# Filler matmuls that keep TensorE busy ahead of four phases, and a later slot for the key-norm products in the projection pipeline

A Trainium2 kernel in raw Bass, reviewed for correctness before it was run.

## The reference

~~~python
import numpy as np
import jax
import jax.numpy as jnp
def _softmax(x, axis=-1):
    return jax.nn.softmax(x, axis=axis)
def _gelu(x):
    return jax.nn.gelu(x, approximate=True)
def _silu(x):
    return jax.nn.silu(x)
def _sigmoid(x):
    return jax.nn.sigmoid(x)
def _layernorm(x, axis=-1, eps=1e-05):
    m = jnp.mean(x, axis=axis, keepdims=True)
    v = jnp.var(x, axis=axis, keepdims=True)
    return (x - m) / jnp.sqrt(v + eps)
def _scatter_add(tgt, idx, src, axis=0):
    return tgt.at[idx].add(src)
def _segment_sum(src, seg, n):
    return jax.ops.segment_sum(src, seg, n)
kernel_name = 'mk_vit_tower_d2_tok_img256_r4_9a2f83'
def setup_inputs(seed: int=0):
    np.random.seed(seed)
    _w = jnp.asarray
    def _rec_inputs():
        import jax
        import jax.numpy as jnp
        _rk = jax.random.key(seed)
        x = -7.10856e-05 + 0.999911 * jax.random.normal(jax.random.fold_in(_rk, 1), (4, 64, 128, 64), jnp.float32)
        return x
    x = _rec_inputs()
    def _L0_tok_setup():
        import jax, jax.numpy as jnp
        import numpy as np
        PATCH_LEN = 16
        STRIDE = 8
        PAD = 8
        key = jax.random.key(seed)
        k1, k2 = jax.random.split(key)
        x = jax.random.normal(k1, (32, 64, 128, 64), dtype=jnp.float32)
        in_feat = 64 * (PATCH_LEN // 2 + 1) * 2
        W = jax.random.normal(k2, (64, in_feat), dtype=jnp.float32) * 0.02
        return {'x': x, 'W': W}
    _L0_tok_all = _L0_tok_setup()
    _L0_tok_in = {k: v for k, v in _L0_tok_all.items() if k in ('W',)}
    del _L0_tok_all
    def _L0_attn_setup():
        import jax, jax.numpy as jnp
        import numpy as np
        import math
        B, T, D_MODEL = (1, 512, 64)
        N_Q, N_KV = (16, 1)
        D_HEAD = D_MODEL // N_KV
        QPG = N_Q // N_KV
        ROPE_BASE = 10000.0
        WINDOW = 128
        EPS = 1.1920929e-07
        NEG = -1e+30
        def _rope(x, base=ROPE_BASE):
            t, d = (x.shape[-2], x.shape[-1])
            freqs = base ** (-2.0 * jnp.arange(d // 2, dtype=jnp.float32) / d)
            theta = jnp.arange(t, dtype=jnp.float32)[:, None] * freqs[None, :]
            cos, sin = (jnp.cos(theta), jnp.sin(theta))
            x1, x2 = (x[..., 0::2], x[..., 1::2])
            r1 = x1 * cos - x2 * sin
            r2 = x1 * sin + x2 * cos
            return jnp.stack([r1, r2], axis=-1).reshape(x.shape)
        def _rmsnorm(x, w):
            return x * jax.lax.rsqrt(jnp.mean(x * x, axis=-1, keepdims=True) + EPS) * w
        key = jax.random.key(seed)
        k0, k1, k2, k3 = jax.random.split(key, 4)
        x = jax.random.normal(k0, (B, T, D_MODEL), dtype=jnp.float32)
        wq = jax.random.normal(k1, (QPG * N_KV * D_HEAD, D_MODEL), dtype=jnp.float32) * 0.02
        wkv = jax.random.normal(k2, (2 * D_HEAD * N_KV, D_MODEL), dtype=jnp.float32) * 0.02
        wo = jax.random.normal(k3, (D_MODEL, D_HEAD * N_Q * N_KV), dtype=jnp.float32) * 0.02
        q_norm_w = jnp.ones((D_HEAD,), dtype=jnp.float32)
        k_norm_w = jnp.ones((D_HEAD,), dtype=jnp.float32)
        return {'x': x, 'wq': wq, 'wkv': wkv, 'wo': wo, 'q_norm_w': q_norm_w, 'k_norm_w': k_norm_w}
    _L0_attn_all = _L0_attn_setup()
    _L0_attn_in = {k: v for k, v in _L0_attn_all.items() if k in ('wq', 'wkv', 'wo', 'q_norm_w', 'k_norm_w')}
    del _L0_attn_all
    def _L0_ffn_setup():
        import jax, jax.numpy as jnp
        import numpy as np
        NUM_EXPERTS = 8
        TOP_K = 2
        B, S, D = (8, 2048, 64)
        def _moe(tokens, router_w, w1, b1, w2, b2):
            N = tokens.shape[0]
            E = router_w.shape[0]
            logits = tokens.astype(jnp.float32) @ router_w.astype(jnp.float32).T
            probs = jax.nn.softmax(logits, axis=-1)
            rw, re = jax.lax.top_k(probs, TOP_K)
            if TOP_K > 1:
                rw = rw / jnp.maximum(rw.sum(-1, keepdims=True), 1e-12)
            rw = rw.astype(tokens.dtype)
            combine = jnp.zeros((N, E), tokens.dtype).at[jnp.arange(N)[:, None], re].set(rw)
            out = tokens
            for e in range(E):
                h = jax.nn.gelu(tokens @ w1[e] + b1[e], approximate=False)
                y = h @ w2[e] + b2[e]
                out = out + combine[:, e:e + 1] * y
            return out
        key = jax.random.key(seed)
        ks = jax.random.split(key, 4)
        scale = 1.0 / np.sqrt(D).astype(np.float32)
        return {'input_embeddings': jax.random.normal(ks[0], (B, S, D), jnp.float32), 'router_w': jax.random.normal(ks[1], (NUM_EXPERTS, D), jnp.float32) * scale, 'w1': jax.random.normal(ks[2], (NUM_EXPERTS, D, D), jnp.float32) * scale, 'b1': jnp.zeros((NUM_EXPERTS, D), jnp.float32), 'w2': jax.random.normal(ks[3], (NUM_EXPERTS, D, D), jnp.float32) * scale, 'b2': jnp.zeros((NUM_EXPERTS, D), jnp.float32)}
    _L0_ffn_all = _L0_ffn_setup()
    _L0_ffn_in = {k: v for k, v in _L0_ffn_all.items() if k in ('router_w', 'w1', 'b1', 'w2', 'b2')}
    del _L0_ffn_all
    def _L1_attn_setup():
        import jax, jax.numpy as jnp
        import numpy as np
        BN_EPS = 1e-05
        key = jax.random.key(seed)
        ks = jax.random.split(key, 12)
        B, N, d_e, d_a = (16, 512, 64, 64)
        s_e = 1.0 / np.sqrt(d_e)
        return {'x': jax.random.normal(ks[0], (B, N, d_e), dtype=jnp.float32), 'Wq': jax.random.uniform(ks[1], (d_e, d_a), jnp.float32, -s_e, s_e), 'bq': jax.random.uniform(ks[2], (d_a,), jnp.float32, -s_e, s_e), 'Wk': jax.random.uniform(ks[3], (d_e, d_a), jnp.float32, -s_e, s_e), 'bk': jax.random.uniform(ks[4], (d_a,), jnp.float32, -s_e, s_e), 'Wv': jax.random.uniform(ks[5], (d_e, d_e), jnp.float32, -s_e, s_e), 'bv': jax.random.uniform(ks[6], (d_e,), jnp.float32, -s_e, s_e), 'Wl': jax.random.uniform(ks[7], (d_e, d_e), jnp.float32, -s_e, s_e), 'bl': jax.random.uniform(ks[8], (d_e,), jnp.float32, -s_e, s_e), 'gamma': jnp.ones((d_e,), jnp.float32), 'beta': jnp.zeros((d_e,), jnp.float32)}
    _L1_attn_all = _L1_attn_setup()
    _L1_attn_in = {k: v for k, v in _L1_attn_all.items() if k in ('Wq', 'bq', 'Wk', 'bk', 'Wv', 'bv', 'Wl', 'bl', 'gamma', 'beta')}
    del _L1_attn_all
    def _L1_ffn_setup():
        import math
        import jax, jax.numpy as jnp
        import numpy as np
        CAPACITY_FACTOR = 1.25
        key = jax.random.key(seed)
        ks = jax.random.split(key, 5)
        B, L, D, F, E = (8, 2048, 64, 256, 8)
        h = jax.random.normal(ks[0], (B, L, D), dtype=jnp.float32)
        gate_w = jax.random.normal(ks[1], (D, E), dtype=jnp.float32) * 0.02
        gate_b = jnp.zeros((E,), dtype=jnp.float32)
        w1 = jax.random.normal(ks[2], (E, D, F), dtype=jnp.float32) * (1.0 / math.sqrt(D))
        b1 = jnp.zeros((E, F), dtype=jnp.float32)
        w2 = jax.random.normal(ks[3], (E, F, D), dtype=jnp.float32) * (1.0 / math.sqrt(F))
        b2 = jnp.zeros((E, D), dtype=jnp.float32)
        return {'h': h, 'gate_w': gate_w, 'gate_b': gate_b, 'w1': w1, 'b1': b1, 'w2': w2, 'b2': b2}
    _L1_ffn_all = _L1_ffn_setup()
    _L1_ffn_in = {k: v for k, v in _L1_ffn_all.items() if k in ('gate_w', 'gate_b', 'w1', 'b1', 'w2', 'b2')}
    del _L1_ffn_all
    return {'x': x, 'L0_tok_W': _L0_tok_in['W'], 'L0_attn_wq': _L0_attn_in['wq'], 'L0_attn_wkv': _L0_attn_in['wkv'], 'L0_attn_wo': _L0_attn_in['wo'], 'L0_attn_q_norm_w': _L0_attn_in['q_norm_w'], 'L0_attn_k_norm_w': _L0_attn_in['k_norm_w'], 'L0_ffn_router_w': _L0_ffn_in['router_w'], 'L0_ffn_w1': _L0_ffn_in['w1'], 'L0_ffn_b1': _L0_ffn_in['b1'], 'L0_ffn_w2': _L0_ffn_in['w2'], 'L0_ffn_b2': _L0_ffn_in['b2'], 'L1_attn_Wq': _L1_attn_in['Wq'], 'L1_attn_bq': _L1_attn_in['bq'], 'L1_attn_Wk': _L1_attn_in['Wk'], 'L1_attn_bk': _L1_attn_in['bk'], 'L1_attn_Wv': _L1_attn_in['Wv'], 'L1_attn_bv': _L1_attn_in['bv'], 'L1_attn_Wl': _L1_attn_in['Wl'], 'L1_attn_bl': _L1_attn_in['bl'], 'L1_attn_gamma': _L1_attn_in['gamma'], 'L1_attn_beta': _L1_attn_in['beta'], 'L1_ffn_gate_w': _L1_ffn_in['gate_w'], 'L1_ffn_gate_b': _L1_ffn_in['gate_b'], 'L1_ffn_w1': _L1_ffn_in['w1'], 'L1_ffn_b1': _L1_ffn_in['b1'], 'L1_ffn_w2': _L1_ffn_in['w2'], 'L1_ffn_b2': _L1_ffn_in['b2']}
def reference(x, L0_tok_W, L0_attn_wq, L0_attn_wkv, L0_attn_wo, L0_attn_q_norm_w, L0_attn_k_norm_w, L0_ffn_router_w, L0_ffn_w1, L0_ffn_b1, L0_ffn_w2, L0_ffn_b2, L1_attn_Wq, L1_attn_bq, L1_attn_Wk, L1_attn_bk, L1_attn_Wv, L1_attn_bv, L1_attn_Wl, L1_attn_bl, L1_attn_gamma, L1_attn_beta, L1_ffn_gate_w, L1_ffn_gate_b, L1_ffn_w1, L1_ffn_b1, L1_ffn_w2, L1_ffn_b2):
    import jax
    import jax.numpy as jnp
    def _L0_tok_ref(x, W):
        import jax, jax.numpy as jnp
        import numpy as np
        PATCH_LEN = 16
        STRIDE = 8
        PAD = 8
        B, C, T, V = x.shape
        xp = jnp.pad(x, ((0, 0), (0, 0), (0, PAD), (0, 0)), mode='edge')
        Tp = T + PAD
        N = (Tp - PATCH_LEN) // STRIDE + 1
        idx = jnp.arange(N)[:, None] * STRIDE + jnp.arange(PATCH_LEN)[None, :]
        patches = xp[:, :, idx, :]
        patches = jnp.transpose(patches, (0, 4, 2, 3, 1))
        xf = jnp.fft.rfft(patches, axis=-2, norm='ortho')
        F = xf.shape[-2]
        x_real = xf.real.reshape(B, V, N, F * C)
        x_imag = xf.imag.reshape(B, V, N, F * C)
        x_emb = jnp.concatenate([x_real, x_imag], axis=-1)
        x_emb = x_emb @ W.T
        return x_emb.reshape(B, V * N, -1)
    def _L0_attn_ref(x, wq, wkv, wo, q_norm_w, k_norm_w):
        import jax, jax.numpy as jnp
        import numpy as np
        import math
        B, T, D_MODEL = (1, 512, 64)
        N_Q, N_KV = (16, 1)
        D_HEAD = D_MODEL // N_KV
        QPG = N_Q // N_KV
        ROPE_BASE = 10000.0
        WINDOW = 128
        EPS = 1.1920929e-07
        NEG = -1e+30
        def _rope(x, base=ROPE_BASE):
            t, d = (x.shape[-2], x.shape[-1])
            freqs = base ** (-2.0 * jnp.arange(d // 2, dtype=jnp.float32) / d)
            theta = jnp.arange(t, dtype=jnp.float32)[:, None] * freqs[None, :]
            cos, sin = (jnp.cos(theta), jnp.sin(theta))
            x1, x2 = (x[..., 0::2], x[..., 1::2])
            r1 = x1 * cos - x2 * sin
            r2 = x1 * sin + x2 * cos
            return jnp.stack([r1, r2], axis=-1).reshape(x.shape)
        def _rmsnorm(x, w):
            return x * jax.lax.rsqrt(jnp.mean(x * x, axis=-1, keepdims=True) + EPS) * w
        Bx, Tx, C = x.shape
        q = x @ wq.T
        kv = x @ wkv.T
        k, v = (kv[..., :N_KV * D_HEAD], kv[..., N_KV * D_HEAD:])
        q = q.reshape(Bx, Tx, QPG, N_KV, D_HEAD).transpose(0, 2, 3, 1, 4)
        k = k.reshape(Bx, Tx, 1, N_KV, D_HEAD).transpose(0, 2, 3, 1, 4)
        v = v.reshape(Bx, Tx, 1, N_KV, D_HEAD).transpose(0, 2, 3, 1, 4)
        q = _rmsnorm(_rope(q), q_norm_w)
        k = _rmsnorm(_rope(k), k_norm_w)
        rows = jnp.arange(Tx)[:, None]
        cols = jnp.arange(Tx)[None, :]
        mask = (cols <= rows) & (rows - cols <= WINDOW)
        scale = 1.0 / math.sqrt(D_HEAD)
        scores = jnp.einsum('bqgtd,bqgsd->bqgts', q, k) * scale
        scores = jnp.where(mask[None, None, None], scores, NEG)
        attn = jax.nn.softmax(scores, axis=-1)
        out = jnp.einsum('bqgts,bqgsd->bqgtd', attn, v)
        out = out.transpose(0, 3, 1, 2, 4).reshape(Bx, Tx, QPG * N_KV * D_HEAD)
        return out @ wo.T
    def _L0_ffn_ref(input_embeddings, router_w, w1, b1, w2, b2):
        import jax, jax.numpy as jnp
        import numpy as np
        NUM_EXPERTS = 8
        TOP_K = 2
        B, S, D = (8, 2048, 64)
        def _moe(tokens, router_w, w1, b1, w2, b2):
            N = tokens.shape[0]
            E = router_w.shape[0]
            logits = tokens.astype(jnp.float32) @ router_w.astype(jnp.float32).T
            probs = jax.nn.softmax(logits, axis=-1)
            rw, re = jax.lax.top_k(probs, TOP_K)
            if TOP_K > 1:
                rw = rw / jnp.maximum(rw.sum(-1, keepdims=True), 1e-12)
            rw = rw.astype(tokens.dtype)
            combine = jnp.zeros((N, E), tokens.dtype).at[jnp.arange(N)[:, None], re].set(rw)
            out = tokens
            for e in range(E):
                h = jax.nn.gelu(tokens @ w1[e] + b1[e], approximate=False)
                y = h @ w2[e] + b2[e]
                out = out + combine[:, e:e + 1] * y
            return out
        b, s, d = input_embeddings.shape
        tokens = input_embeddings.reshape(b * s, d)
        return _moe(tokens, router_w, w1, b1, w2, b2).reshape(b, s, d)
    def _L1_attn_ref(x, Wq, bq, Wk, bk, Wv, bv, Wl, bl, gamma, beta):
        import jax, jax.numpy as jnp
        import numpy as np
        BN_EPS = 1e-05
        q = x @ Wq + bq
        k = x @ Wk + bk
        v = x @ Wv + bv
        d_a = q.shape[-1]
        score = jnp.einsum('bnd,bmd->bnm', q, k) / jnp.asarray(d_a, q.dtype)
        score = jax.nn.softmax(score, axis=2)
        attn = jnp.einsum('bnm,bmd->bnd', score, v)
        h = attn @ Wl + bl
        mean = jnp.mean(h, axis=(0, 1))
        var = jnp.mean((h - mean) ** 2, axis=(0, 1))
        y = jax.nn.relu((h - mean) * jax.lax.rsqrt(var + BN_EPS) * gamma + beta)
        return y + x
    def _L1_ffn_ref(h, gate_w, gate_b, w1, b1, w2, b2):
        import math
        import jax, jax.numpy as jnp
        import numpy as np
        CAPACITY_FACTOR = 1.25
        B, L, D = h.shape
        E = gate_w.shape[1]
        T = B * L
        C = max(1, math.ceil(CAPACITY_FACTOR * T / E))
        x = h.reshape(T, D)
        logits = x @ gate_w + gate_b
        probs = jax.nn.softmax(logits, axis=-1)
        idx = jnp.argmax(probs, axis=-1)
        prb = jnp.take_along_axis(probs, idx[:, None], axis=1)[:, 0]
        one_hot = jax.nn.one_hot(idx, E, dtype=jnp.float32)
        pos = (jnp.cumsum(one_hot, axis=0) * one_hot).sum(-1).astype(jnp.int32) - 1
        kept = pos < C
        pos_safe = jnp.where(kept, pos, C)
        buf = jnp.zeros((E, C, D), dtype=h.dtype).at[idx, pos_safe].set(x, mode='drop')
        hmid = jax.nn.relu(jnp.einsum('ecd,edf->ecf', buf, w1) + b1[:, None, :])
        ybuf = jnp.einsum('ecf,efd->ecd', hmid, w2) + b2[:, None, :]
        pos_g = jnp.minimum(pos, C - 1)
        y_tok = ybuf[idx, pos_g] * (prb * kept)[:, None]
        y = y_tok.reshape(B, L, D)
        y = jnp.nan_to_num(y, nan=0.0, posinf=10000.0, neginf=-10000.0)
        return y
    h = _L0_tok_ref(x, L0_tok_W)
    h = h + _L0_attn_ref(_layernorm(h, axis=-1), L0_attn_wq, L0_attn_wkv, L0_attn_wo, L0_attn_q_norm_w, L0_attn_k_norm_w)
    h = h + _L0_ffn_ref(_layernorm(h, axis=-1), L0_ffn_router_w, L0_ffn_w1, L0_ffn_b1, L0_ffn_w2, L0_ffn_b2)
    h = h + _L1_attn_ref(_layernorm(h, axis=-1), L1_attn_Wq, L1_attn_bq, L1_attn_Wk, L1_attn_bk, L1_attn_Wv, L1_attn_bv, L1_attn_Wl, L1_attn_bl, L1_attn_gamma, L1_attn_beta)
    h = h + _L1_ffn_ref(_layernorm(h, axis=-1), L1_ffn_gate_w, L1_ffn_gate_b, L1_ffn_w1, L1_ffn_b1, L1_ffn_w2, L1_ffn_b2)
    return h
_drawn_inputs = setup_inputs
def setup_inputs(seed=0):
    import zlib
    import numpy as np
    out = dict(_drawn_inputs(seed))
    spreads = {'L0_attn_q_norm_w': (1.0, 0.6),
     'L0_attn_k_norm_w': (1.0, 0.6),
     'L0_ffn_b1': (0.0, 0.1),
     'L0_ffn_b2': (0.0, 0.1),
     'L1_attn_gamma': (1.0, 0.2),
     'L1_attn_beta': (0.0, 0.1),
     'L1_ffn_gate_b': (0.0, 0.1),
     'L1_ffn_b1': (0.0, 0.8),
     'L1_ffn_b2': (0.0, 0.8)}
    factors = {'L1_attn_bq': 34.736, 'L1_attn_bk': 64.0, 'L1_attn_bv': 64.0, 'L1_attn_bl': 64.0}
    for name, (base, spread) in spreads.items():
        noise = np.random.default_rng([zlib.crc32(name.encode()), seed]).standard_normal(out[name].shape)
        drawn = base * np.exp(spread * noise) if base else spread * noise
        out[name] = jnp.asarray(drawn.astype(out[name].dtype))
    for name, factor in factors.items():
        out[name] = (out[name] * factor).astype(out[name].dtype)
    return out
~~~

## The kernel before

This version passed the check below.

Parts that the change does not touch are left out, as marked.

~~~python
from contextlib import ExitStack
import numpy as np
import concourse.bass as bass
from concourse import mybir
F32 = mybir.dt.float32
BF16 = mybir.dt.bfloat16
I32 = mybir.dt.int32
U32 = mybir.dt.uint32
ALU = mybir.AluOpType
ACT = mybir.ActivationFunctionType
X = mybir.AxisListType.X
P = 128
IMAGES, CH, T, V = 4, 64, 128, 64
D = 64
PATCH, STRIDE = 16, 8
NPATCH = T // STRIDE
SEQ = V * NPATCH
TILES = SEQ // P
ALLT = IMAGES * TILES
FREQ = PATCH // 2 + 1
HEADS = 16
PAIRS = HEADS // 2
WINDOW = 128
CHUNK = 32
CHUNKS = SEQ // CHUNK
SPAN = WINDOW + CHUNK
EARLY = WINDOW // CHUNK
NQ = 4
E = 8
F1 = 256
FCH = E * F1 // P
GROUP_TILES = 4
GROUPS = ALLT // GROUP_TILES
GT = GROUP_TILES * P
CAPACITY = -(-5 * IMAGES * SEQ // (4 * E))
LN_EPS = 1e-5
BN_EPS = 1e-5
RMS_EPS = 1.1920929e-07
HUGE = 3.4028235e38
HALF = 512
Q_COLS, K_COLS, MOE_COLS, Q1_COLS = 0, 2 * PAIRS * P, 2 * (PAIRS + 1) * P, 2 * (PAIRS + 1) * P + E * D
K1_COLS = Q1_COLS + P
PROJ = K1_COLS + P
FFN_COLS = FCH * P + E
SLOT_TILES = E * CAPACITY // P
HALF_TILES = SLOT_TILES // 2
SLOT_ROWS = CAPACITY // SLOT_TILES
CHUNKS_X = HALF_TILES // 4
PER_EXPERT = CAPACITY // P
class Chain:
    def __init__(self, engine, sem):
        self.engine, self.sem, self.n = engine, sem, 0
    def step(self, ins):
        self.n += 1
        ins.then_inc(self.sem, 1)
        self.engine.wait_ge(self.sem, self.n)
def program(nc, inp, out, sent_rows, answered_rows):
    with ExitStack() as ctx:
        def sb(name, shape, dt=F32):
            return ctx.enter_context(nc.sbuf_tensor(name, shape, dt))
        def sem(name):
            return ctx.enter_context(nc.semaphore(name))
        ps = ctx.enter_context(nc.psum_tensor("ps", [P, 8, HALF], F32))
        bank = [ps[:, i, :] for i in range(8)]
        shapes = {k: (list(v.shape), v.dtype) for k, v in inp.items()}
        loaded = ["ident", "dft", "rope_cos", "rope_sin", "lower", "first_weight",
                  "tok_w", "by_head", "wv0", "wo0", "router", "moe_b1", "moe_w2", "wvT1", "wl1", "proj_w"]
        big1 = sb("big1", [P, PAIRS, SEQ])
        big2 = sb("big2", [P, PAIRS, SEQ])
        early = ("ident", "wvT1", "wl1", "moe_w2")
        aside = ("tok_w", "moe_w2")
        sbuf = {k: sb("s_" + k, *shapes[k]) for k in loaded if k not in aside}
# ... lines 73 to 75 left out
        moe_b2_rows = big2[:, 0, P + E // 2 * D:P + E // 2 * D + E * D]
        proj_w = sbuf["proj_w"]
        moe_w2 = sb("moe_w2", [P, E // 2, D])
        row_of_t_rows = big2[:, 0, 0:P]
        window_mask_rows = big2[:, 1, 0:(EARLY + 1) * SPAN].rearrange("p (v k) -> p v k", k=SPAN)
        row_of_t = sb("row_of_t", [P, P], BF16)
        window_mask = sb("window_mask", [P, EARLY + 1, SPAN], BF16)
        ident, lower = sbuf["ident"], sbuf["lower"]
        qn, kn, wqk = sb("qn", [P, 1]), sb("kn", [P, 1]), sb("wqk", [P, 1])
        bq, bk = sb("bq", [P, 1]), sb("bk", [P, 1])
# ... lines 86 to 96 left out
        xb = sb("xb", [P, STRIDE, SEQ])
        xflat = xb[:].rearrange("p r s -> p (r s)")
        taken = 0
        def from_xb(n, dt=F32):
            nonlocal taken
            taken += n
            ap = xflat[:, taken - n:taken]
            return ap if dt == F32 else ap.bitcast(dt)
        ffn_w = from_xb(FFN_COLS)
# ... lines 106 to 117 left out
        st = sb("st", [P, 8, TILES])
        xT = sb("xT", [P, HALF])
        qT = big1[:].rearrange("p a n -> p (a n)").rearrange("p (c a t) -> p c a t", a=PAIRS, t=CHUNK)
        sq = big2[:].rearrange("p a n -> p (a n)").rearrange("p (c a t) -> p c a t", a=PAIRS, t=CHUNK)
        oT = big2
        work = sb("work", [P, 4 * HALF])
        prod = xflat[:, 3 * SEQ:7 * SEQ].rearrange("p (a c n) -> p a c n", a=2, c=2)
        probs = work[:, 0:3 * NQ * SPAN].rearrange("p (a q k) -> p a q k", a=3, q=NQ)
        rq = sb("rq", [P, CHUNKS, 2, 2])
# ... lines 127 to 133 left out
        tmp, moe = vrem[:, 0:TILES, :], vrem[:, TILES:2 * TILES, :]
        turned = sb("turned", [P, 2 * HALF])
        pT = sb("pT", [P, 2, (NQ + 1) * P])
        values = xflat[:, 3 * SEQ // 2:2 * SEQ].rearrange("p (i d) -> p i d", d=D)
        k_turned = xflat[:, 2 * SEQ:3 * SEQ]
        outT = work[:, 2 * HALF:3 * HALF]
        tokensT = turned[:, 0:HALF]
        k_squares = turned[:]
        diag = turned[:]
# ... lines 143 to 159 left out
        S = sems
        late = [k for k in loaded if k not in early and k not in ("tok_w", "dft")]
        LATER = 16 * (len(late) + 5)
# ... lines 163 to 202 left out
        def both_products(banks, cols):
            for w in range(2):
                ins = nc.tensor.matmul(bank[banks + w][:], proj_w[half_rows(w), cols], xT[half_rows(w), :], start=True,
                                       stop=True)
            return ins
        def both_banks(first):
            return ps[:, first:first + 2, :].rearrange("p a n -> p (a n)")
        def turn_normed(pe, at):
            pe.wait_ge(S["xn_ready"], 1)
            for j in range(TILES // 2):
                ins = nc.tensor.transpose(bank[at + j // 2][:, P * (j % 2):P * (j % 2) + P], xn[:, j].rearrange("p w d -> p (w d)"), ident[:])
                if j % 2:
                    ins.then_inc(S["xT_psum"], 1)
        def turned_scalar(a, at):
            a.wait_ge(S["xT_psum"], 1)
            nc.scalar.activation(xT[:, 0:HALF // 2], bank[at][:, 0:HALF // 2], ACT.Copy)
        def turned_vector(v, at):
            v.wait_ge(S["xT_psum"], 2)
            v.tensor_copy(xT[:, HALF // 2:], bank[at + 1][:, 0:HALF // 2])
        def setup(block):
            @block.sync
# ... lines 224 to 252 left out
            def _(v):
# ... lines 254 to 263 left out
                for k in range(3):
                    ins = v.tensor_tensor(part_of[:, k:k + 1], ident[:, k:k + 1], ident[:, D + k:D + k + 1], ALU.add)
                ch.step(ins)
                ch.step(v.tensor_reduce(part_of[:, 3:4], part_of[:, 0:3], X, ALU.add))
                v.tensor_scalar(part_rows[:], zeros[:], part_of[:, 3:4], None, ALU.add)
                room = big2[:, 6:8, :].rearrange("p a n -> p (a n)")
                split_bias(v, ch, moe_b2_rows, moe_b2[:], room[:, 0:E * D // 2].bitcast(BF16),
                           room[:, E * D:E * D + E * D // 2].bitcast(BF16), room[:, 2 * E * D:3 * E * D])
                v.tensor_tensor(both_halves[:], ident[:, 0:D], ident[:, D:P], ALU.add)
                for half in range(2):
                    r = slice(D * half, D * half + CHUNK)
# ... lines 275 to 296 left out
                for r in range(2):
                    ins = nc.tensor.matmul(bank[1][half_rows(r), D:2 * D], sbuf["wvT1"][:], sbuf["wl1"][:], start=True,
                                           stop=True)
                ins.then_inc(S["proj_done"], 1)
                pe.wait_ge(S["xn_ready"], 1)
                pe.wait_ge(S["x_loaded"], 16)
                for r in range(STRIDE):
                    ins = token_products(r)
                ins.then_inc(S["prod_done"], 1)
            @block.scalar
            def _(a):
                load_x(nc.scalar, 0, S["x_loaded"])
                a.wait_ge(S["prod_done"], 1)
                nc.scalar.activation(tokensT, bank[5][:], ACT.Copy)
        def load_x(sp, b, s):
            sp.dma_start(xb[:], inp["x"][bass.ds(b, 1)].rearrange("b p r s -> (b p) r s")).then_inc(s, 16)
        def token_products(r):
            for w in range(2):
                ins = nc.tensor.matmul(bank[5][D * w:D * w + D, :], weff[:, r, :], xb[:, r, w * HALF:(w + 1) * HALF],
                                       start=(r == 0), stop=(r == STRIDE - 1))
            return ins
        def turn_halves(src, done):
            for j in range(TILES // 2):
                ins = nc.tensor.transpose(bank[3][:, P * j:P * j + P], src[:, P * j:P * j + P], ident[:])
            ins.then_inc(done, 1)
        def tokens(block):
            @block.tensor
            def _(pe):
                turn_halves(tokensT, S["tok_done"])
                turn_normed(pe, 1)
            @block.scalar
            def _(a):
                a.wait_ge(S["tok_done"], 1)
                nc.scalar.activation(h[:].rearrange("p (w j) d -> p j w d", w=2),
                                     bank[3][:].rearrange("p (j w d) -> p j w d", w=2, d=D), ACT.Copy).then_inc(S["h_ready"], 1)
                turned_scalar(a, 1)
            @block.vector
            def _(v):
                ch = Chain(v, S["dve_chain"])
                v.wait_ge(S["h_ready"], 1)
                layernorm(v, ch, h[:], xn_in_order, tmp, moe, st, TILES)
                turned_vector(v, 1)
        PAIR_ORDER = (PAIRS, *range(PAIRS))
        UNITS = 2 * len(PAIR_ORDER)
        K_SUMS, K_VALUES, K_NORMS = 3, 4, 6
        Q_SUMS = (12, 20)
        ROPE = (sbuf["rope_cos"], sbuf["rope_sin"])
        def project(block):
            @block.tensor
            def _(pe):
                def k_sums():
                    pe.wait_ge(S["square_done"], 1)
                    for i in range(TILES):
                        ins = nc.tensor.matmul(bank[7][:, i:i + 1], k_squares[:, P * i:P * i + P],
                                               sbuf["by_head"][:, 0:1], start=True, stop=True)
                    ins.then_inc(S["v_psum"], 1)
                def token_values():
                    pe.wait_ge(S["v_dve"], 1)
                    for j in range(TILES // 2):
                        for w in range(2):
                            ins = nc.tensor.matmul(bank[6 + w][:, D * j:D * j + D], xT[half_rows(w), P * j:P * j + P],
                                                   sbuf["wv0"][half_rows(w), :], start=True, stop=True)
                    ins.then_inc(S["v_psum"], 1)
                def k_norms():
                    pe.wait_ge(S["v_act"], 1)
                    pe.wait_ge(S["k_root"], 1)
                    for w in range(2):
                        ins = nc.tensor.matmul(bank[6 + w][:], ones[:], diag[:, w * HALF:(w + 1) * HALF], start=True,
                                               stop=True)
                    ins.then_inc(S["v_psum"], 1)
                def q_sums(hh):
                    pe.wait_ge(S["square_done"], 5 + 4 * hh)
                    if hh == 0:
                        pe.wait_ge(S["v_dve"], 2)
# ... lines 371 to 379 left out
                for s in range(Q_SUMS[1] + 1):
                    if s < UNITS:
# ... lines 382 to 386 left out
                        both_products(2 * (s % 3), slice(first, first + P)).then_inc(S["proj_done"], 1)
                    if s == K_SUMS:
                        k_sums()
                    if s == K_VALUES:
                        token_values()
                    if s == K_NORMS:
                        k_norms()
                    if s in Q_SUMS:
                        q_sums(Q_SUMS.index(s))
            @block.scalar
            def _(a):
                for u, pair in enumerate(PAIR_ORDER):
# ... lines 399 to 403 left out
                    else:
                        nc.scalar.activation(k_squares, src, ACT.Square).then_inc(S["square_done"], 1)
                    if 2 * u == K_VALUES:
                        a.wait_ge(S["v_psum"], 2)
                        nc.scalar.activation(values.rearrange("p (w n) d -> p w (n d)", w=2), ps[:, 6:8, 0:HALF // 2],
                                             ACT.Copy).then_inc(S["v_act"], 1)
            @block.sync
# ... lines 411 to 424 left out
                                     values[CHUNK * s:CHUNK * s + CHUNK, :, :]).then_inc(S["x_loaded"], 16)
                        n += 1
                sp.wait_ge(S["x_loaded"], 16 * n)
            @block.vector
            def _(v):
                ch = Chain(v, S["dve_chain"])
                def q_sums(hh):
                    for w in range(2):
                        v.wait_ge(S["ssq_done"], 2 * hh + w + 1)
                        ch.step(v.transpose(sums_turned, bank[6 + w][:]))
                        v.sem_inc(S["q_root"], 1)
                        ch.step(v.tensor_scalar(rq[:, w * CHUNKS // 2:(w + 1) * CHUNKS // 2, :, hh],
                                                sums_turned.rearrange("p (c e) -> p c e", e=32)[:, :, 0:2], D * RMS_EPS,
                                                None, ALU.add))
                v.wait_ge(later_sem, LATER)
                for s in range(UNITS):
                    u, c = divmod(s, 2)
                    v.wait_ge(S["proj_done"], s + 1)
                    if u >= 2:
                        v.wait_ge(S["rot_done"], u - 1)
                    v.tensor_tensor(prod[:, u % 2, c, :], both_banks(2 * (s % 3)), ROPE[c][:],
                                    ALU.mult).then_inc(S["prod_done"], 1)
                    if s == K_SUMS:
                        v.wait_ge(S["v_psum"], 1)
                        ch.step(v.tensor_scalar(rk[:], bank[7][:, 0:TILES], D * RMS_EPS, None, ALU.add))
                        v.sem_inc(S["v_dve"], 1)
                        one_over_root(v, ch, rk[:], rk[:])
                        v.tensor_tensor(diag[:].rearrange("p (i k) -> p i k", k=P), rows(ident[:], TILES), bc(rk[:], P),
                                        ALU.mult).then_inc(S["k_root"], 1)
                    if s == K_NORMS:
                        v.wait_ge(S["v_psum"], 3)
                        v.scalar_tensor_tensor(out=kT[:, WINDOW:], in0=k_turned, scalar=wqk[:, 0:1], in1=both_banks(6),
                                               op0=ALU.mult, op1=ALU.mult).then_inc(S["v_dve"], 1)
                    if s == Q_SUMS[0]:
                        q_sums(0)
                q_sums(1)
                one_over_root(v, ch, rqflat, rqflat)
            @block.gpsimd
            def _(g):
                g.memset(vwin[:, 0:NQ, :], 0.0).then_inc(S["set_ready"], 1)
                for u, pair in enumerate(PAIR_ORDER):
                    g.wait_ge(S["prod_done"], 2 * u + 2)
                    dst, first, second = k_turned, prod[:, u % 2, 0, :], prod[:, u % 2, 1, :]
                    if pair < PAIRS:
                        dst = qT[:, :, pair, :]
                        first, second = (z.rearrange("p (c t) -> p c t", t=CHUNK) for z in (first, second))
                    g.tensor_tensor(dst, first, second, ALU.add).then_inc(S["rot_done"], 1)
        def windowed(block, b):
            @block.sync
            def _(sp):
                load_x(sp, b + 1, S["x_loaded"])
                sp.wait_ge(S["x_loaded"], 16)
            def s_banks(c):
                return slice(2 * (c % 2), 2 * (c % 2) + 2)
            def row_max(c):
                return ps[:, s_banks(c), HALF - 2:HALF]
            @block.tensor
            def _(pe):
                def scores(c):
# ... lines 484 to 503 left out
                def turn(c):
# ... lines 505 to 507 left out
                    for q in range(NQ + 1):
                        for r in range(2):
                            src = probs[half_rows(r), c % 3, q, 0:P] if q < NQ else own[half_rows(r), c % 2, :]
                            ins = nc.tensor.transpose(bank[4 + r][:, D * q:D * q + D], src, ident[half_rows(r), half_rows(r)])
                    ins.then_inc(S["transposed"], 1)
                def values(c):
# ... lines 514 to 537 left out
                for p in range(PAIRS):
                    for w in range(2):
                        ins = nc.tensor.matmul(bank[0][D * w:D * w + D, :], sbuf["wo0"][:, p, :],
                                               oT[:, p, w * HALF:(w + 1) * HALF], start=(p == 0), stop=(p == PAIRS - 1))
                ins.then_inc(S["proj_done"], 1)
                pe.wait_ge(S["x_loaded"], 16)
# ... lines 544 to 628 left out
        hT = big2_flat.rearrange("p (b k n) -> p b k n", b=2, k=E // 2)
        yw = xflat[:, 0:4 * E * D].rearrange("p (a e d) -> p a e d", a=4, e=E)
        halves_sum = xflat[:, 2 * SEQ:2 * SEQ + ALLT * D].rearrange("p (i s d) -> p s i d", s=2, d=D)
        quarters_sum = xflat[:, 4 * SEQ:4 * SEQ + 2 * ALLT * D].rearrange("p (i s d) -> p s i d", s=4, d=D)
        of_round = [slice(ALLT // 2 * k, ALLT // 2 * (k + 1)) for k in range(2)]
        def tiles_of(b):
            return slice(TILES * b, TILES * b + TILES)
        def normalize(v, ch):
            for at in of_round:
                ch.step(v.tensor_reduce(sn[0][:, at], res[:, at, :], X, ALU.add))
                ch.step(v.tensor_scalar(sn[1][:, at], sn[0][:, at], 1.0 / D, None, ALU.mult))
                v.tensor_tensor(hl[:, at, :], res[:, at, :], bc(sn[1][:, at], D), ALU.subtract).then_inc(S["high_done"], 1)
            for k, at in enumerate(of_round):
                v.wait_ge(S["rest_done"], k + 1)
                ins = v.tensor_reduce(sn[2][:, at], squared[:, at, :], X, ALU.add)
            ch.step(ins)
            ch.step(v.tensor_scalar(sn[3], sn[2], 1.0 / D, LN_EPS, ALU.mult, ALU.add))
            one_over_root(v, ch, sn[4], sn[3])
            for b in range(IMAGES):
                at = tiles_of(b)
                v.tensor_tensor(normed_in_order[:, b], hl[:, at, :].rearrange("p (w j) d -> p w j d", w=2),
                                bc(sn[4][:, at], D).rearrange("p (w j) d -> p w j d", w=2),
                                ALU.mult).then_inc(S["xn_ready"], 1)
        def add_normed(g):
            g.wait_ge(S["xn_ready"], IMAGES)
            for b in range(IMAGES):
                by_half = res[:, tiles_of(b), :].rearrange("p (w j) d -> p w j d", w=2)
                g.tensor_tensor(by_half, by_half, normed_in_order[:, b], ALU.add).then_inc(S["set_ready"], 1)
        def squares_of(a):
            for k, at in enumerate(of_round):
                a.wait_ge(S["high_done"], k + 1)
                nc.scalar.activation(squared[:, at, :], hl[:, at, :], ACT.Square).then_inc(S["rest_done"], 1)
        def turn_image(pe, b, at):
            pe.wait_ge(S["xn_ready"], b + 1)
            for j in range(TILES // 2):
                ins = nc.tensor.transpose(bank[at][:, P * j:P * j + P], normed_pairs[:, b, j], ident[:])
            ins.then_inc(S["xT_psum"], 1)
        def keep_turned(a, b, at):
            a.wait_ge(S["xT_psum"], b + 1)
            nc.scalar.activation(turned_all[:, b], bank[at][:], ACT.Copy).then_inc(S["xT_act"], 1)
        def image_products(banks, cols, b):
            for w in range(2):
                ins = nc.tensor.matmul(bank[banks + w][:], proj_w[half_rows(w), cols], turned_all[half_rows(w), b],
                                       start=True, stop=True)
            return ins
        def experts(block):
            comb = lg[7]
            @block.tensor
            def _(pe):
                for b in range(IMAGES):
                    turn_image(pe, b, b)
                for b in range(IMAGES):
                    pe.wait_ge(S["xT_act"], b + 1)
                    for j in range(TILES // 2):
                        for w in range(2):
                            col = E * (TILES // 2 * b + j)
                            ins = nc.tensor.matmul(bank[6 + w][:, col:col + E], turned_all[half_rows(w), b, P * j:P * j + P],
                                                   sbuf["router"][half_rows(w), :], start=True, stop=True)
                ins.then_inc(S["tok_done"], 1)
                def hidden(n):
                    b, k = divmod(n, E // 2)
                    if n >= 2:
                        pe.wait_ge(S["exp_done"], n - 2 + 2)
                    image_products(2 * (n % 2), slice(MOE_COLS + P * k, MOE_COLS + P * k + P), b).then_inc(S["proj_done"], 1)
                def outputs(i):
                    b, t = divmod(i, TILES)
                    if i == 0:
                        pe.wait_ge(S["h_ready"], 1)
                    if t == 0:
                        pe.wait_ge(S["exp_done"], 1 + E // 2 * (b + 1))
                    if i >= 2:
                        pe.wait_ge(S["prod_done"], i - 1)
                    at = 4 + 2 * (i % 2)
                    for r in range(2):
                        nc.tensor.matmul(bank[at + r][:, 0:HALF // 2], part_rows[half_rows(r)],
                                         moe_b2[half_rows(r)].rearrange("p (k r d) -> p r k d", r=2, d=D)[:, r],
                                         start=True, stop=True, skip_group_check=True)
                    for k in range(E // 2):
                        for r in range(2):
                            ins = nc.tensor.matmul(bank[at + r][:, D * k:D * k + D],
                                                   hT[half_rows(r), b % 2, k, P * t:P * t + P], moe_w2[half_rows(r), k, :],
                                                   start=False, stop=True, skip_group_check=True)
# ... lines 711 to 733 left out
            def _(v):
# ... lines 735 to 765 left out
                for i in range(ALLT):
# ... lines 767 to 769 left out
                    if i >= 4:
                        v.wait_ge(S["scaled"], i - 3)
                    at = 4 + 2 * (i % 2)
                    gate = comb[:, ALLT // 2 * w + TILES // 2 * b + j, :].rearrange("p (k r) -> p r k", r=2)
                    v.tensor_tensor(yw[:, i % 4].rearrange("p (r k) d -> p r k d", r=2),
                                    ps[:, at:at + 2, 0:HALF // 2].rearrange("p r (k d) -> p r k d", d=D),
                                    gate.unsqueeze(3).to_broadcast([P, 2, E // 2, D]),
                                    ALU.mult).then_inc(S["prod_done"], 1)
# ... lines 778 to 789 left out
                    else:
                        ch.step(g.tensor_tensor(yw[:, i % 4, 0:4, :], yw[:, i % 4, 0:4, :], yw[:, i % 4, 4:8, :], ALU.add))
                        g.tensor_tensor(halves_sum[:, :, i // 2, :], yw[:, i % 4, 0:2, :], yw[:, i % 4, 2:4, :],
                                        ALU.add).then_inc(S["scaled"], 1)
        qT1 = big1_flat[:, 2 * ALLT * D:4 * ALLT * D].rearrange("p (b n) -> p b n", b=IMAGES)
        kT1 = xflat[:, 0:4 * SEQ].rearrange("p (b n) -> p b n", b=IMAGES)
        v1 = xflat[:, 4 * SEQ:6 * SEQ].rearrange("p (i d) -> p i d", d=D)
        p1 = big2[:, 0:2, :]
        pT1 = big2[:, 2:4, :]
        oT1 = big2[:, 4, 0:2 * P].rearrange("p (a q) -> p a q", a=2)
        def of_half(turned_tile, r):
            return turned_tile.rearrange("p (k r t) -> p r k t", r=2, t=D)[:, r]
        def full(block):
            @block.tensor
            def _(pe):
                def projections(b):
                    pe.wait_ge(S["xT_act"], b + 1)
                    if b:
                        pe.wait_ge(S["h_ready"], b)
                        pe.wait_ge(S["square_done"], b)
                        pe.wait_ge(S["v_act"], b)
                    for n, first in enumerate((Q1_COLS, K1_COLS)):
                        image_products(2 * n, slice(first, first + P), b).then_inc(S["proj_done"], 1)
                    for j in range(TILES // 2):
                        for w in range(2):
                            ins = nc.tensor.matmul(bank[4 + w][:, D * j:D * j + D],
                                                   turned_all[half_rows(w), b, P * j:P * j + P],
                                                   wvl[half_rows(w), :], start=True, stop=True)
                    ins.then_inc(S["proj_done"], 1)
                turn_image(pe, 0, 6)
                turn_image(pe, 1, 7)
                for b in range(IMAGES):
                    projections(b)
                    if b + 2 < IMAGES:
                        turn_image(pe, b + 2, 6 + b)
                def scores(i):
                    if i == 0:
                        pe.wait_ge(S["h_ready"], IMAGES)
                        pe.wait_ge(S["square_done"], IMAGES)
                    if i >= 2:
                        pe.wait_ge(S["exp_done"], i - 1)
                    b, t = divmod(i, TILES)
                    for w in range(2):
                        ins = nc.tensor.matmul(bank[2 * (i % 2) + w][:], qT1[half_rows(w), b, P * t:P * t + P],
                                               kT1[half_rows(w), b, w * HALF:(w + 1) * HALF], start=True, stop=True)
                    ins.then_inc(S["scores_done"], 1)
                def turn(i):
                    pe.wait_ge(S["exp_done"], i + 1)
                    if i == 0:
                        pe.wait_ge(S["v_act"], IMAGES)
                    else:
                        pe.wait_ge(S["pT_ready"], i)
                        pe.wait_ge(S["pTr_ready"], i)
                    for k in range(8):
                        for r in range(2):
                            ins = nc.tensor.transpose(bank[4 + r][:, D * k:D * k + D],
                                                      p1[half_rows(r), i % 2, P * k:P * k + P],
                                                      ident[half_rows(r), half_rows(r)])
                    ins.then_inc(S["transposed"], 1)
                def values(i):
# ... lines 850 to 874 left out
            def _(a):
# ... lines 876 to 878 left out
                for b in range(IMAGES):
# ... lines 880 to 883 left out
                    nc.scalar.activation(v1[:, tiles_of(b), :].rearrange("p (w j) d -> p w (j d)", w=2),
                                         ps[:, 4:6, 0:HALF // 2], ACT.Copy).then_inc(S["v_act"], 1)
                    if b + 2 < IMAGES:
                        keep_turned(a, b + 2, 6 + b)
# ... lines 888 to 977 left out
                ch.step(v.tensor_copy(var_row[:], mean_row[:]))
                ch.step(v.tensor_tensor(var_row[:], var_row[:], gammarow[:], ALU.mult))
                ch.step(v.tensor_tensor(hl[:], hl[:], rows(var_row[:], ALLT), ALU.mult))
                ch.step(v.tensor_tensor(hl[:], hl[:], rows(betarow[:], ALLT), ALU.add))
                ch.step(v.scalar_tensor_tensor(out=res[:], in0=hl[:], scalar=0.0, in1=res[:], op0=ALU.max, op1=ALU.add))
        G = GROUP_TILES
        xn_all = big1_flat[:, 0:ALLT * D].rearrange("p (i d) -> p i d", d=D)
        xn_turned = big1_flat[:, ALLT * D:2 * ALLT * D].rearrange("p (j n) -> p j n", n=P)
        came = big1_flat[:, 2 * ALLT * D:2 * ALLT * D + SLOT_TILES * D].rearrange("p (t n) -> p t n", n=2 * D)
        fetched = xn_all
        came_turned = big2_flat[:, 0:HALF_TILES * P].rearrange("p (t n) -> p t n", n=P)
        squares = big2_flat[:, HALF_TILES * P:HALF_TILES * P + ALLT * D].rearrange("p (i d) -> p i d", d=D)
        answers = big2_flat[:, HALF_TILES * P:HALF_TILES * P + SLOT_TILES * D].rearrange(
            "p (e j d) -> p e j d", e=E, d=D)
        hid_at = HALF_TILES * P + SLOT_TILES * D
        hid = big2_flat[:, hid_at:hid_at + 4 * CAPACITY].rearrange("p (b f n) -> p b f n", b=2, f=2)
        y_gated, y_finite = (vwin[:].rearrange("p c d -> p (c d)")[:, G * D * k:G * D * (k + 1)] for k in range(2))
        maski = vwin[:].rearrange("p c d -> p (c d)")[:, 2 * G * D:3 * G * D].bitcast(I32)
        y_out = vrem[:].rearrange("p (g i) d -> p g (i d)", i=G)
        sa = [st_all[:, k, :] for k in range(8)]
        PAIR_TILES = ALLT // 2
        COLS = 2 * E
        def in_order(e, f):
            return hid[:, e % 2, f, :].rearrange("p (t a s) -> p a t s", a=2, s=SLOT_ROWS)
        def both(n):
            return ps[:, 2 * (n % 3):2 * (n % 3) + 2, 0:CAPACITY // 2].rearrange("p a (t s) -> p a t s", s=SLOT_ROWS)
        def routed(block):
            @block.tensor
            def _(pe):
                for j in range(PAIR_TILES):
                    if j % 4 == 0:
                        pe.wait_ge(S["xn_ready"], j // 4 + 1)
                    ins = nc.tensor.transpose(bank[j // 4][:, P * (j % 4):P * (j % 4) + P],
                                              xn_all[:, 2 * j:2 * j + 2, :].rearrange("p a d -> p (a d)"), ident[:])
                    if j % 4 == 3:
                        ins.then_inc(S["xT_psum"], 1)
                for j in range(PAIR_TILES):
                    if j % 4 == 0:
                        pe.wait_ge(S["xT_act"], j // 4 + 1)
                    for a in range(2):
                        r = slice(D * a, D * a + D)
                        ins = nc.tensor.matmul(bank[6 + a][:, E * j:E * j + E], xn_turned[r, j, :],
                                               ffn_w[r, FCH * P:FFN_COLS], start=True, stop=True)
                ins.then_inc(S["tok_done"], 1)
                pe.wait_ge(S["bias_ready"], 1)
                chosen = la[4].rearrange("p i e -> p (i e)")
                nc.tensor.matmul(bank[5][:, 0:ALLT * E], lower[:], chosen, start=True, stop=True)
                nc.tensor.matmul(bank[5][:, ALLT * E:2 * ALLT * E], ones[:], chosen, start=True,
                                 stop=True).then_inc(S["ssq_done"], 1)
                for t in range(HALF_TILES):
                    if t % 4 == 0:
                        pe.wait_ge(S[f"back{t // 4}"], 16)
                    ins = nc.tensor.transpose(bank[t // 4][:, P * (t % 4):P * (t % 4) + P], came[:, t, :], ident[:])
                    if t % 4 == 3:
                        ins.then_inc(S["turned_back"], 1)
                def hidden(n):
                    e, f = divmod(n, 2)
                    if n < 3:
                        pe.wait_ge(S["xT_dve"], (HALF_TILES // 4) // 2)
# ... lines 1037 to 1080 left out
            def _(v):
# ... lines 1082 to 1160 left out
                for gg in range(GROUPS):
                    v.wait_ge(S[f"got{gg}"], 16 * G)
                    at = slice(gg * G, gg * G + G)
                    ch.step(v.tensor_tensor(y_gated.rearrange("p (i d) -> p i d", d=D), fetched[:, at, :],
                                            bc(gates[:, at], D), ALU.mult))
                    v.memset(y_finite, 0.0)
                    ch.step(v.tensor_tensor(maski, y_gated, y_gated, ALU.is_equal))
# ... lines 1168 to 1171 left out
                    ch.step(v.copy_predicated(y_finite, maski, ten_k[:, 1, :]))
                    v.tensor_tensor(y_out[:, gg, :], y_finite, res[:, at, :].rearrange("p i d -> p (i d)"),
                                    ALU.add).then_inc(S["last"], 1)
            @block.gpsimd
# ... lines 1176 to 1210 left out
def constants():
    f = np.float32
    c = {"ident": np.eye(P, dtype=f), "lower": np.triu(np.ones((P, P), f))}
    k, n = np.arange(FREQ)[:, None], np.arange(PATCH)[None, :]
    ang = 2 * np.pi * k * n / PATCH
# ... lines 1216 to 1219 left out
    c["rope_cos"] = np.tile(np.cos(theta), (2, 1)).astype(f)
    c["rope_sin"] = np.tile(np.sin(theta) * sign, (2, 1)).astype(f)
    t = np.arange(CHUNK)
    c["row_of_t"] = np.tile(np.eye(CHUNK, dtype=f), (1, NQ))
# ... lines 1224 to 1231 left out
    c["first_weight"] = np.tile(np.arange(E, 0, -1, dtype=f), (P, 1))
    return c
def layouts(i):
# ... lines 1235 to 1245 left out
    return {
# ... lines 1247 to 1252 left out
        "router": two(a["L0_ffn_router_w"].T),
        "proj_w": two(np.concatenate([q, k, w1.transpose(2, 0, 1, 3).reshape(D, E * D), *[a["L1_attn_Wq"]] * 2,
                                      *[a["L1_attn_Wk"]] * 2], axis=1)),
        "moe_b1": a["L0_ffn_b1"].reshape(E // 2, P).T,
# ... lines 1257 to 1268 left out
def kernel(**inputs):
# ... lines 1270 to 1273 left out
    for name, a in {**constants(), **layouts(inputs)}.items():
        a = np.ascontiguousarray(a)
        arrays[f"in_{name}"] = a
        args[name] = nc.dram_tensor(f"in_{name}", a.shape, mybir.dt.from_np(a.dtype), kind="ExternalInput").ap()
    out = nc.dram_tensor("out", (IMAGES * SEQ, D), F32, kind="ExternalOutput").ap()
    sent = nc.dram_tensor("sent_rows", (E * CAPACITY + IMAGES * SEQ, D), F32, kind="Internal").ap()
    answered = nc.dram_tensor("answered_rows", (E * CAPACITY, D), F32, kind="Internal").ap()
# ... lines 1281 to 1284 left out
~~~

## The change

The tensor engine idles while layer norms run at the start of the token, expert, full-attention and routed phases, so its clock drops before the real matmuls arrive. A helper issues a few identity products into a PSUM bank that is free at that point, with nobody reading the result. In the projection phase the key-norm matmul moves from unit 6 to unit 8 and its consumer on the vector engine to unit 9. TensorE then no longer stalls on the scalar engine's value copy, nor VectorE on the norm product.

~~~diff
--- before.py
+++ after.py
@@ -32,8 +32,9 @@
 GROUP_TILES = 4
 GROUPS = ALLT // GROUP_TILES
 GT = GROUP_TILES * P
 CAPACITY = -(-5 * IMAGES * SEQ // (4 * E))
+IDLE_PRODUCTS = 11
 LN_EPS = 1e-5
 BN_EPS = 1e-5
 RMS_EPS = 1.1920929e-07
 HUGE = 3.4028235e38
@@ -322,8 +323,9 @@
         def tokens(block):
             @block.tensor
             def _(pe):
                 turn_halves(tokensT, S["tok_done"])
+                idle_products(5, 6, xflat[:, 0:HALF])
                 turn_normed(pe, 1)
             @block.scalar
             def _(a):
                 a.wait_ge(S["tok_done"], 1)
@@ -337,9 +339,9 @@
                 layernorm(v, ch, h[:], xn_in_order, tmp, moe, st, TILES)
                 turned_vector(v, 1)
         PAIR_ORDER = (PAIRS, *range(PAIRS))
         UNITS = 2 * len(PAIR_ORDER)
-        K_SUMS, K_VALUES, K_NORMS = 3, 4, 6
+        K_SUMS, K_VALUES, K_NORMS, K_SCALED = 3, 4, 8, 9
         Q_SUMS = (12, 20)
         ROPE = (sbuf["rope_cos"], sbuf["rope_sin"])
         def project(block):
             @block.tensor
@@ -450,9 +452,9 @@
                         v.sem_inc(S["v_dve"], 1)
                         one_over_root(v, ch, rk[:], rk[:])
                         v.tensor_tensor(diag[:].rearrange("p (i k) -> p i k", k=P), rows(ident[:], TILES), bc(rk[:], P),
                                         ALU.mult).then_inc(S["k_root"], 1)
-                    if s == K_NORMS:
+                    if s == K_SCALED:
                         v.wait_ge(S["v_psum"], 3)
                         v.scalar_tensor_tensor(out=kT[:, WINDOW:], in0=k_turned, scalar=wqk[:, 0:1], in1=both_banks(6),
                                                op0=ALU.mult, op1=ALU.mult).then_inc(S["v_dve"], 1)
                     if s == Q_SUMS[0]:
@@ -670,12 +672,16 @@
             for w in range(2):
                 ins = nc.tensor.matmul(bank[banks + w][:], proj_w[half_rows(w), cols], turned_all[half_rows(w), b],
                                        start=True, stop=True)
             return ins
+        def idle_products(at, n=IDLE_PRODUCTS, moved=proj_w[:, 0:HALF]):
+            for _ in range(n):
+                nc.tensor.matmul(bank[at][:], ident[:], moved, start=True, stop=True)
         def experts(block):
             comb = lg[7]
             @block.tensor
             def _(pe):
+                idle_products(7)
                 for b in range(IMAGES):
                     turn_image(pe, b, b)
                 for b in range(IMAGES):
                     pe.wait_ge(S["xT_act"], b + 1)
@@ -815,8 +821,9 @@
                             ins = nc.tensor.matmul(bank[4 + w][:, D * j:D * j + D],
                                                    turned_all[half_rows(w), b, P * j:P * j + P],
                                                    wvl[half_rows(w), :], start=True, stop=True)
                     ins.then_inc(S["proj_done"], 1)
+                idle_products(5)
                 turn_image(pe, 0, 6)
                 turn_image(pe, 1, 7)
                 for b in range(IMAGES):
                     projections(b)
@@ -1003,8 +1010,9 @@
             return ps[:, 2 * (n % 3):2 * (n % 3) + 2, 0:CAPACITY // 2].rearrange("p a (t s) -> p a t s", s=SLOT_ROWS)
         def routed(block):
             @block.tensor
             def _(pe):
+                idle_products(5)
                 for j in range(PAIR_TILES):
                     if j % 4 == 0:
                         pe.wait_ge(S["xn_ready"], j // 4 + 1)
                     ins = nc.tensor.transpose(bank[j // 4][:, P * (j % 4):P * (j % 4) + P],
~~~

## The check

The check is the build for the chip, then a run in the instruction-level simulator with its race detector on. The run must end, and the outputs must be finite and agree with the reference within bounds. The ways it can end:

A. it passes
B. a data race: two accesses to the same memory (SBUF, PSUM or DRAM) that nothing orders, a PSUM bank conflict among them
C. a semaphore race: a wait that different increments can meet, or an increment or clear that is not ordered with a wait and can change what the wait sees
D. deadlock or hang: instructions wait on each other for ever, whether the build finds the cycle, the simulator stops, or the run times out
E. NaN or inf turns up in an output or on the way
F. wrong values: finite, but they differ from the reference by more than the check allows
G. a read of memory that was never written or still holds another tile's data, or an access out of bounds
H. the build refuses the kernel: no space, an operand or instruction that the hardware rules do not allow, or a check of the builder such as low-precision accumulation
I. the chip stops the program with an error

## The review, before the run

**Filler operands.** Three calls read `proj_w[:, 0:HALF]`. The tensor has 128 rows and 3072 columns, and these columns are Q weights that TensorE already reads in `project`, so the load is ordered before `experts`. The `tokens` call reads `xflat[:, 0:HALF]` instead, because `proj_w` belongs to the late loads. `load_x` fills all of `xb`, and TensorE has waited on `x_loaded` in `setup` or `windowed` before its token products. Visible projection scratch in `xb` starts at column 1536 (`values`), and `ffn_w` belongs to the routed phase. In `tokens` the visible vector work goes to `xn`, `vrem`, `st` and `xT`.

**Legality.** Each product is a 128x128 fp32 stationary by 512 fp32 columns, exactly one bank, the same shape as `ones[:]` by `diag`. `idle_products` is defined after `tokens`, but `setup` likewise calls the later `token_products`, so the phase bodies run after all the definitions.

**Bank 5 in `tokens`.** Its last reader is the copy into `tokensT` in the previous block. `turn_halves(tokensT, ...)` already opened this block with no wait on that copy, so the block boundary orders it. ScalarE reads bank 3 meanwhile, and the later transposes use banks 1 and 2. `project` next writes bank 5 from TensorE.

**Bank 7 in `experts`.** Image transposes use banks 0 to 3. Router products into 6 and 7 follow in TensorE order, and their reader needs `tok_done`. Its first 128 columns are overwritten with `start=True`. `outputs` also begins with a `start=True` product, so the filler's written-bits do not leak into a sum.

**Bank 5 in `full` and `routed`.** In `full`, `turn_image` uses 6 and 7, and bank 5 is rewritten by the value products before `proj_done` releases the reader. In `routed`, the first transposes use 0 to 3, and the `lower` and `ones` products rewrite all 512 columns before `ssq_done`. No accumulation group is open there.

**Semaphores.** The fillers neither increment nor wait, so no count changes.

**Key norms, TensorE side.** At s=8 `k_norms` waits for `v_act` 1 and `k_root` 1. `k_root` comes from vector unit 3. `v_act` comes from ScalarE at u=2, which depends on `prod_done` 5 and vector unit 4. TensorE has already issued unit 4, so there is no cycle.

**Key norms, VectorE side.** At s=9 it waits `proj_done` 10, then `v_psum` 3. TensorE issues `k_norms` before unit 9, so that increment is already in its past. `v_psum` still goes sums, values, norms, from one engine.

**Banks 6 and 7 in `project`.** Values are written at s=4 and copied by ScalarE. `k_norms` overwrites them after `v_act`, and VectorE reads them at s=9. The next writer is `q_sums(0)` at s=12, guarded by `pe.wait_ge(S["v_dve"], 2)`, which the s=9 instruction raises. Its `square_done` 5 needs `prod_done` 9, which is vector unit 8. All the TensorE work that unit 9 needs precedes s=12.

**Longer lifetimes.** `diag` must survive in `turned` until s=8; the next vector scratch step is `q_sums(0)` at s=12, after VectorE has seen `v_psum` 3. `k_turned` is written once, at u=0, and `prod` lies above it at 3*SEQ. VectorE has waited `rot_done` 3 by s=9. `kT` is finished before `windowed`. The arithmetic is unchanged.

**Least trust.** The default `moved=proj_w[:, 0:HALF]`. The Q columns are dead after attention, and some buffer definitions are not shown. If `squared`, say, were laid over them, ScalarE's squares would race with the fillers. The visible scratch reuses buffers such as `big1`, `big2`, `xb`, `vrem` and `vwin`, never `proj_w`, and its Q1/K1 columns stay live into `full`.

A 0.92, B 0.04, C 0.005, D 0.01, E 0.003, F 0.007, G 0.005, H 0.008, I 0.002.
Forecast: A.

## The result

The version passed the check. It also gave the right result on a Trainium2 chip.

## An earlier try

An earlier version of this change failed with a data race:

~~~text
RaceCondition: Single-core race (core 0)
READ(s_proj_w) without proper synchronization with prior op WRITE(s_proj_w) that updates later_loaded to 160, but this READ only waited on later_loaded >= 0. The prior op is SDMA packets on HWDGE queue of SP (qSPDynamicHW) engines 0,1,2,3,4,5,6,7,8,9,10,11,12,13,14,15 (#28 on engine 0).
Prior Instruction I-80 :  SP DMACopy out=[dt.float32@s_proj_w_set:[[3072, 128], [1, 3072]]] in=[dt.float32@in_proj_w_set:[[3072, 128], [1, 3072]]] queue=qSPDynamicHW mode=Copy oob_is_err=True cce_op=AluOpType.bypass single_packet=False ant_dge_precooked=True  update:S[later_loaded]+=16
Current Instruction I-346 :  PE Matmult out=[dt.float32@ps_set+2560:[[4096, 128], [1, 512]]] in=[dt.float32@s_proj_w_set:[[3072, 128], [1, 512]], dt.float32@s_ident_set:[[128, 128], [1, 128]]] start_tensor_calc=True stop_tensor_calc=True tile_size=(128, 128) tile_position=(0, 0) 
~~~

From that version to this one:

~~~diff
--- before.py
+++ after.py
@@ -318,19 +318,19 @@
             return ins
         def turn_halves(src, done):
             for j in range(TILES // 2):
                 ins = nc.tensor.transpose(bank[3][:, P * j:P * j + P], src[:, P * j:P * j + P], ident[:])
             ins.then_inc(done, 1)
         def tokens(block):
             @block.tensor
             def _(pe):
                 turn_halves(tokensT, S["tok_done"])
-                idle_products(5, 6)
+                idle_products(5, 6, xflat[:, 0:HALF])
                 turn_normed(pe, 1)
             @block.scalar
             def _(a):
                 a.wait_ge(S["tok_done"], 1)
                 nc.scalar.activation(h[:].rearrange("p (w j) d -> p j w d", w=2),
                                      bank[3][:].rearrange("p (j w d) -> p j w d", w=2, d=D), ACT.Copy).then_inc(S["h_ready"], 1)
                 turned_scalar(a, 1)
             @block.vector
             def _(v):
@@ -667,21 +667,21 @@
             ins.then_inc(S["xT_psum"], 1)
         def keep_turned(a, b, at):
             a.wait_ge(S["xT_psum"], b + 1)
             nc.scalar.activation(turned_all[:, b], bank[at][:], ACT.Copy).then_inc(S["xT_act"], 1)
         def image_products(banks, cols, b):
             for w in range(2):
                 ins = nc.tensor.matmul(bank[banks + w][:], proj_w[half_rows(w), cols], turned_all[half_rows(w), b],
                                        start=True, stop=True)
             return ins
-        def idle_products(at, n=IDLE_PRODUCTS):
+        def idle_products(at, n=IDLE_PRODUCTS, moved=proj_w[:, 0:HALF]):
             for _ in range(n):
-                nc.tensor.matmul(bank[at][:], ident[:], proj_w[:, 0:HALF], start=True, stop=True)
+                nc.tensor.matmul(bank[at][:], ident[:], moved, start=True, stop=True)
         def experts(block):
             comb = lg[7]
             @block.tensor
             def _(pe):
                 idle_products(7)
                 for b in range(IMAGES):
                     turn_image(pe, b, b)
                 for b in range(IMAGES):
                     pe.wait_ge(S["xT_act"], b + 1)
~~~

## Which parts matter

Each of these was run through the same check:

- the change without its part at lines 326 to 326 (from `turn_normed(pe, 1)`) of the kernel before: passed the check

## Why

**The operand of the filler in `tokens`.** This is the place the runs decide. The earlier try called `idle_products(5, 6)` there and read `proj_w`. It failed with "READ(s_proj_w) without proper synchronization", because the read "only waited on later_loaded >= 0" while the load brings that semaphore to 160.

The numbers fit. The `late` list has ten names (`rope_cos`, `rope_sin`, `lower`, `first_weight`, `by_head`, `wv0`, `wo0`, `router`, `moe_b1`, `proj_w`). The tenth DMA therefore reaches 16*10 = 160, and `LATER` is 16*15 = 240. The output offset 2560 is 5*512, which is bank 5. Among the printed lines `v.wait_ge(later_sem, LATER)` appears only in `project`, after `tokens`.

The version checked here passes `xflat[:, 0:HALF]` instead. TensorE has already waited `pe.wait_ge(S["x_loaded"], 16)` in `setup` or `windowed` before it reads `xb`. Among the visible parts of `xb` that `project` uses again, the lowest is `values`, at column 3*1024/2 = 1536, above the 512 columns that the filler reads.

**The run with that part left out.** Without the filler in `tokens` the version also passed. That filler is not needed for correctness. The other three fillers and the moved key norms are clean together without it. No run separates those from each other.

**The default operand elsewhere.** `experts`, `full` and `routed` read `proj_w[:, 0:HALF]`. `both_products` already reads those columns on TensorE in `project`, in a version that passed, so the load is ordered by then. The pass also says that no racing write covers those columns later. Not every buffer definition is visible, so that last point rests on the check.

**The filler banks.** In the printed lines no engine reads a filler result. In `tokens` ScalarE reads bank 3 while the filler writes bank 5, and the transposes that follow use banks 1 and 2. A filler on bank 3 would have raced with the copy into `h` (not run).

In `experts` the first 128 columns of bank 7 are rewritten by the router products on the same engine before `tok_done`. In `full` the value products rewrite the columns that are read from bank 5 before `proj_done`. In `routed` the `lower` and `ones` products rewrite all of bank 5 before `ssq_done`.

These products start with `start=True`. The Trainium skill's page "PSUM — Partial Sum Buffer" says that such a first product clears the written bits of the whole bank on the quadrants it writes, so the bits a filler leaves do not reach a later sum.

**The moved key norms.** TensorE issues `k_norms` at s=8, before unit 9. VectorE at s=9 first waits `proj_done` 10 and then `v_psum` 3, which comes earlier in TensorE's order.

`k_norms` waits for `k_root` from VectorE at s=3. It also waits for `v_act`, which ScalarE posts at u=2 after `v_psum` 2. All of these need only units that TensorE issued before s=8.

Banks 6 and 7 are outside the unit products, whose banks are 2*(s%3) and the next one, so 0 to 5. Their next writer is `q_sums(0)` at s=12, behind `pe.wait_ge(S["v_dve"], 2)`, and the instruction at s=9 raises that.

If `K_SCALED` had been past 12, VectorE would have entered its own `q_sums(0)` first and waited on `ssq_done`. TensorE would still be waiting on `v_dve` 2, a hang (not run; it assumes that the `ssq_done` increments in the left-out lines follow that wait).

**Not settled.** No run gives a time, so nothing shown says whether the fillers or the later slot gain speed.

## On a chip

This version also gave the right result on a Trainium2 chip, so what stays open is whether the fillers do their job there. The Trainium skill's page "TensorE: Matmul & The Clock Gate" ties the clock to activity in a free-running window of about 3.4 µs. No timing of these fillers is shown, on the chip or in the simulator.

## The review in hindsight

The forecast was right. The step that decided it was: "The `tokens` call reads `xflat[:, 0:HALF]` instead, because `proj_w` belongs to the late loads." The earlier try failed on just that operand in that block, so the review had found the one place where the author's fix mattered.

The count for `project` also held: `k_norms` at s=8 ahead of unit 9, the wait for `v_psum` 3 at s=9, and `v_dve` 2 before `q_sums(0)` at s=12.

The least-trusted place, the default `moved=proj_w[:, 0:HALF]`, was a sensible choice. `proj_w` was the buffer of the earlier race, though the review's worry was a later overlay and not the load. It left that worry open at 0.04 for B, and the passing check closed it. There is no real flaw in the argument that the visible lines would have exposed.

## What to carry to other kernels

A matmul whose result nobody reads still reads its operands, and the race detector holds it to that. When filler work goes into an early phase, check for each operand that the issuing engine has already passed a wait covering its load; a wait by another engine in a later phase does not help. When a producer and its consumer move to later slots, count the waits again up to the next writer of the same banks.
